# A change to a kernel

A Trainium2 kernel in raw Bass. Each change is traced through the code before it is run; then its result is given, and at the end why.

## The inputs

From the reference program:

~~~python
kernel_name = 'mk_gnn_resnorm_d4_gnn_r32_3aa79d'
~~~

The reference program's inputs, by name, type and shape:

~~~text
x: float32 [3125, 64]
src: int32 [103125]
dst: int32 [103125]
edge_type_8: int32 [103125]
L0_gnn_rel_weight: float32 [8, 4, 64, 64]
L0_gnn_attn_vec: float32 [8, 4, 64]
L0_gnn_rel_emb: float32 [8, 64]
L1_gnn_W: float32 [64, 64]
L1_gnn_b: float32 [64]
L2_gnn_weight: float32 [64, 64]
L2_gnn_bias: float32 [64]
~~~

## The kernel

This version passes the check below. Parts that the changes do not touch are left out, as marked.

~~~python
from contextlib import ExitStack
import concourse.bass as bass
from concourse import mybir
P = 128
F32 = mybir.dt.float32
F16 = mybir.dt.float16
BF16 = mybir.dt.bfloat16
I32 = mybir.dt.int32
ALU = mybir.AluOpType
ACT = mybir.ActivationFunctionType
X = mybir.AxisListType.X
N, D = 3125, 64
E = 103125
R, H = 8, 4
NT = -(-N // P)
FULL = N // P
REST = N - FULL * P
NP = NT * P
# ... lines 19 to 21 left out
WIN = 8
WINS = -(-N // WIN)
BLOCKS = EP // P
PI, PC = 108, 4
ITEMS = PI * PC
COLS = 2 * ITEMS
CELLS = NT * WIN
CI, CC = 108, 12
CITEMS = CI * CC
STEP = 3
ROUND = 4 * STEP
SPAN = ROUND + 1
S = 4
STEPS = COLS // S
BODY = 8
# ... lines 37 to 47 left out
def wait(eng, sem, value):
    eng.wait_ge(sem, value)
    eng.nop(nofuse=True)
def chain(eng, sem, start=0):
    count = [start]
    def step(ins):
        count[0] += 1
        ins.then_inc(sem, 1)
        eng.wait_ge(sem, count[0])
        return ins
# ... lines 58 to 74 stand in the diff
    v(eng.tensor_scalar(n2, n2, 1e-20, None, ALU.max))
    eng.sem_inc(n2_ready, 1)
    eng.wait_ge(norm_ready, k)
    v(eng.tensor_scalar(t, t, 0.1, 1e-10, ALU.mult, ALU.max))
# ... lines 79 to 119 left out
        block = s.block()
        @block.gpsimd
        def _(pool):
            pool.memset(g.ident[:], 0.0).then_inc(filled, 1)
            pool.wait_ge(filled, 1)
            pool.affine_select(out=g.ident[:], in_=g.ident[:], compare_op=ALU.not_equal, fill=1.0, base=0,
                               pattern=[[-1, P]], channel_multiplier=1).then_inc(made, 1)
            pool.iota(g.count[:], [[1, P]], base=0, channel_multiplier=0,
                      allow_small_or_imprecise_dtypes=True).then_inc(made, 1)
            pool.iota(g.count_b[:], [[1, 2 * P]], base=0, channel_multiplier=0,
                      allow_small_or_imprecise_dtypes=True).then_inc(made, 1)
        @block.vector
        def _(dve):
            dve.wait_ge(made, 3)
            dve.tensor_copy(g.ident_b[:], g.ident[:]).then_inc(filled, 1)
            dve.tensor_copy(g.ident_h[:], g.ident[:]).then_inc(filled, 1)
            dve.memset(g.one[:], 1.0).then_inc(filled, 1)
            dve.wait_ge(filled, 4)
def stage_edges(nc, g, src, dst, et):
    with Scope(nc, "stage") as s:
        pad_dst, pad_zero = s.sb("pad_dst", [1, EP - E], I32), s.sb("pad_zero", [1, EP - E], I32)
        filled, stored, x_cleared = s.sem("filled"), s.sem("stored"), s.sem("x_cleared")
        block = s.block()
        @block.vector
        def _(dve):
            dve.memset(pad_dst[:], int(PAD_DST)).then_inc(filled, 1)
            dve.memset(pad_zero[:], 0).then_inc(filled, 1)
            dve.memset(g.x[:], 0.0).then_inc(x_cleared, 1)
        @block.sync
        def _(sp):
            row = lambda a: a.rearrange("(a n) -> a n", a=1)
            for flat, given in ((g.flat_src, src), (g.flat_dst, dst), (g.flat_et, et)):
                sp.dma_start(flat[0:E].rearrange("(a n) -> a n", a=125), given.rearrange("(a n) -> a n", a=125)).then_inc(stored, 16)
            sp.wait_ge(filled, 2)
            for flat, pad in ((g.flat_src, pad_zero), (g.flat_dst, pad_dst), (g.flat_et, pad_zero)):
                sp.dma_start(row(flat[E:EP]), pad[:]).then_inc(stored, 16)
            sp.wait_ge(x_cleared, 1)
            sp.dma_start(g.x[:, 0:FULL, :], g.x_in[0:FULL * P, :].rearrange("(t p) d -> p t d", p=P)).then_inc(stored, 16)
            sp.dma_start(g.x[0:REST, FULL, :], g.x_in[FULL * P:N, :]).then_inc(stored, 16)
            sp.wait_ge(stored, 8 * 16)
def walk(nc, g, s, name, row_len, lanes, cols, tile, tiles, unit):
# ... lines 161 to 172 left out
    with Scope(nc, f"{name}_walk") as w:
        loaded, counted, compared, summed, own = (w.sem(n) for n in ("loaded", "counted", "compared", "summed", "own"))
        block = w.block()
        @block.sync
        def _(sp):
            ends = g.flat_dst.rearrange("(a b n) -> a b n", a=lr, n=row_len)
            sp.dma_start(last[:], ends[:, :, row_len - 1], allow_slow_non_contiguous=True).then_inc(loaded, 16)
        @block.gpsimd
        def _(pool):
            pool.iota(edge[:], [[tile, tiles - 1]], base=tile, channel_multiplier=0,
                      allow_small_or_imprecise_dtypes=True).then_inc(counted, 1)
            pool.iota(number[:], [[lanes, cols]], base=0, channel_multiplier=1,
                      allow_small_or_imprecise_dtypes=True).then_inc(counted, 1)
        @block.tensor
        def _(pe):
            pe.wait_ge(compared, 1)
            for c in range(lc):
                m = pe.matmul(starts[:, 0:tiles - 1], g.ones_b[0:lr, :], below[:, c, :], start=(c == 0), stop=(c == lc - 1))
            m.then_inc(summed, 1)
# ... lines 192 to 215 left out
        block = w.block()
        @block.gpsimd
        def _(pool):
            for flat, out in zip(flats, outs):
                for c in range(cols):
                    pool.indirect_dma_start(
                        out=out[:, c, :], out_offset=None, in_=flat.rearrange("(r n) -> r n", n=row_len),
                        in_offset=bass.IndirectOffsetOnAxis(ap=row_int[:, c:c + 1], axis=0)).then_inc(landed, 16)
            pool.wait_ge(landed, 16 * len(flats) * cols)
        @block.sync
        def _(sp):
            sp.dma_start(tile_dram[0:lanes * cols].rearrange("(c p) -> p c", p=lanes), tile_int[:],
                         allow_slow_non_contiguous=True).then_inc(stored, 16)
            sp.wait_ge(stored, 16)
def items_layer0(nc, g):
    with Scope(nc, "it0") as s:
# ... lines 232 to 236 left out
        turned = [s.ps(f"turned{k}", [P, PC, P]) for k in range(2)]
        with Scope(nc, "it0b") as q:
            own, ready, turn, copied, stored = (q.sem(n) for n in ("own", "ready", "turn", "copied", "stored"))
# ... lines 240 to 277 left out
            def _(sp):
                sp.wait_ge(ready, 1)
                sp.dma_start(g.key_dram[1:1 + ITEMS * PAIR].rearrange("(c p n) -> p c n", c=PC, n=PAIR), key[:]).then_inc(stored, 16)
                ends = g.key_dram[0:2 + ITEMS * PAIR].rearrange("(a n) -> a n", a=1)
                sp.dma_start(ends[:, 0:1], guard[:, 0:1]).then_inc(stored, 16)
                sp.dma_start(ends[:, 1 + ITEMS * PAIR:2 + ITEMS * PAIR], guard[:, 1:2]).then_inc(stored, 16)
                sp.wait_ge(stored, 48)
def node_table(nc, g, attn_vec, xT, factor):
    with Scope(nc, "node") as s:
        av, avT = s.sb("av", [R * H, D]), s.sb("avT", [D, R * H])
        sq = s.sb("sq", [P, NT, D])
# ... lines 289 to 291 left out
        loaded, own, turn, turned, dots, table, stored, n2_ready, norm_ready, ratio_ready, log_ready = (
            s.sem(n) for n in ("loaded", "own", "turn", "turned", "dots", "table", "stored", "n2_ready", "norm_ready",
                               "ratio_ready", "log_ready"))
        block = s.block()
# ... lines 296 to 298 left out
        def _(sp):
            sp.dma_start(av[:], attn_vec.rearrange("r h d -> (r h) d")).then_inc(loaded, 16)
            sp.wait_ge(table, 1)
            sp.dma_start(g.node_dram.rearrange("(t p) d -> p t d", p=P), g.node[:]).then_inc(stored, 16)
            sp.wait_ge(stored, 16)
        @block.tensor
        def _(pe):
            pe.wait_ge(loaded, 16)
            pe.transpose(pv[0:D, 0:R * H], av[:], g.ident[0:R * H, 0:R * H]).then_inc(turn, 1)
            for n, q in enumerate(groups):
                if n >= 2:
                    pe.wait_ge(turned, n)
                for i in range(q, min(q + 4, NT)):
                    m = pe.transpose(px[n % 2][0:D, i - q, :], g.x[:, i, :], g.ident[:])
                m.then_inc(turn, 1)
            pe.wait_ge(turned, 1 + len(groups))
# ... lines 315 to 319 left out
        def _(act):
            atanh_ratio_scalar(act, n2[:], t[:], w1[:], n2_ready, norm_ready, ratio_ready, log_ready, 1)
        @block.vector
        def _(dve):
            v = chain(dve, own)
            dve.wait_ge(turn, 1)
            dve.tensor_copy(avT[:], pv[0:D, 0:R * H]).then_inc(turned, 1)
            for n, q in enumerate(groups):
                dve.wait_ge(turn, n + 2)
                k = min(4, NT - q)
                dve.tensor_copy(xT[:, q:q + k, :], px[n % 2][0:D, 0:k, :]).then_inc(turned, 1)
            v(dve.tensor_copy(g.node[:, :, 0:D], g.x[:]))
            v(dve.tensor_tensor(sq[:], g.x[:], g.x[:], ALU.mult))
            v(dve.tensor_reduce(n2[:], sq[:], X, ALU.add))
            v(dve.tensor_copy(g.node[:, :, D:D + 1], n2[:].unsqueeze(2)))
            dve.wait_ge(dots, 1)
            for b in range(2):
                k = min(half, NT - b * half)
                v(dve.tensor_copy(g.node[:, b * half:b * half + k, D + 1:NODE],
                                  pd[:, b, 0:k * R * H].rearrange("p (t c) -> p t c", t=k)))
            dve.sem_inc(table, 1)
            atanh_ratio_vector(v, dve, n2[:], t[:], w1[:], w2[:], factor[:], n2_ready, norm_ready, ratio_ready, log_ready, 1)
def message_table(nc, g, rel_weight, xT, factor):
# ... lines 343 to 353 stand in the diff
        def _(sp):
            sp.dma_start(w[:], rel_weight.rearrange("r h i o -> i r h o")).then_inc(loaded, 16)
            for i in range(NT):
                b = i % 2
                sp.wait_ge(row_ready, i + 1)
                sp.dma_start(g.msg_dram[i * P * R:(i + 1) * P * R, :].rearrange("(p r) c -> p (r c)", r=R),
                             row[:, b].rearrange("p a c -> p (a c)")).then_inc(row_stored[b], 16)
            sp.wait_ge(row_stored[0], 16 * ((NT + 1) // 2))
            sp.wait_ge(row_stored[1], 16 * (NT // 2))
        @block.tensor
        def _(pe):
# ... lines 365 to 371 stand in the diff
                m.then_inc(product, 1)
        @block.scalar
        def _(act):
            for i in range(NT):
# ... lines 376 to 383 stand in the diff
                act.activation(th[:, b], nrm[:, b], ACT.Tanh, scale=0.1).then_inc(tanh_done, 1)
        @block.vector
# ... lines 386 to 392 stand in the diff
                v(dve.tensor_reduce(m2[:, b], sq[:, b], X, ALU.add))
# ... lines 394 to 399 stand in the diff
                v(dve.tensor_scalar(u[:, b], u[:, b], 1e-06, 0.5, ALU.add, ALU.mult))
                v(dve.reciprocal(lam[:, b], u[:, b]))
                v(dve.reciprocal(coef[:, b], nrm[:, b]))
                v(dve.tensor_tensor(coef[:, b], coef[:, b], th[:, b], ALU.mult))
                v(dve.tensor_scalar(coef[:, b], coef[:, b], f, 10.0, ALU.mult, ALU.mult))
                v(dve.tensor_tensor(coef[:, b], coef[:, b], lam[:, b], ALU.mult))
# ... lines 406 to 412 stand in the diff
    c.first_round = first_round
    c.lane, c.cell = s.sb("lane", [P, 2, STEP, P], BF16), s.sb("cell", [P, 2, STEP, CELLS], BF16)
    c.off = s.sb("off", [P, STEP, P], BF16)
    c.cell_now, c.lane_now = s.sb("cell_now", [P, 2 * ROUND]), s.sb("lane_now", [P, 2 * ROUND])
    c.part = [s.ps(f"counts{k}", [P, 2, 512]) for k in range(2)]
    c.own, c.lane_own, c.lane_ready, c.cell_ready, c.part_ready, c.copied, c.flush_ready, c.flushed = (
        s.sem(n) for n in ("counts_own", "lane_own", "lane_ready", "cell_ready", "counts_ready", "counts_copied",
                           "flush_ready", "flushed"))
    return c
def counts_tensor(pe, c, step, k):
    wait(pe, c.cell_ready, step + 1)
    wait(pe, c.lane_ready, step + 1)
    for j in range(STEP):
        m = pe.matmul(c.part[k][:, j // 2, j % 2 * CELLS:(j % 2 + 1) * CELLS], c.lane[:, k, j, :], c.cell[:, k, j, :],
                      start=True, stop=True)
    m.then_inc(c.part_ready, 1)
# ... lines 429 to 435 stand in the diff
    for j in range(STEP):
        at = k * STEP + j
        m = act.activation(c.off[:, j, :], g.count_b[:, 0:P], ACT.Square, bias=c.lane_now[:, at:at + 1])
    m.then_inc(c.lane_own, 1)
    act.wait_ge(c.lane_own, 2 * k + 2)
    act.activation(c.lane[:, k % 2], c.off[:], ACT.Relu, bias=g.one[:], scale=-1.0).then_inc(c.lane_own, 1)
    act.wait_ge(c.lane_own, 2 * k + 3)
# ... lines 443 to 448 stand in the diff
        wait(act, c.flushed, r * 32 + 16 * q + 16)
        act.copy(g.windows[:, 1 - q, CELLS:].bitcast(F32), g.zeros[:])
    act.copy(g.got[:, k % 4, 0:2 * CELLS], c.part[k % 2][:, 0, 0:2 * CELLS])
    act.copy(g.got[:, k % 4, 2 * CELLS:], c.part[k % 2][:, 1, 0:CELLS]).then_inc(c.copied, 1)
def counts_sync(sp, g, c, last):
    rounds = CITEMS // ROUND // 2
    def flush(n, q, wait_for):
        wait_for(sp, c.flush_ready, n + 1)
        base = sp.value_load(g.base[0:1, bass.ds(n + c.first_round, 1)], min_val=0, max_val=WINS - 1)
# ... lines 458 to 460 left out
    with sp.Fori(0, rounds // 2) as r:
        for q in range(2):
            flush(r * 2 + q, q, wait)
    if last:
        flush(rounds, 0, lambda eng, sem, value: eng.wait_ge(sem, value))
def window_starts(nc, g, items):
    return nc.values_load_multi_w_load_instructions(
        g.starts[0:1, items], engines=[mybir.EngineType.DVE], min_val=0, max_val=ROUND * CELLS,
        skip_runtime_bounds_check_because="from one item to the next the window goes up by at most one")[1]
def counts_vector(nc, dve, g, c, r, k, meanwhile=lambda j: None):
    step, q, two, four = r * BODY + k, k // 4, k % 2, k % 4
    if k == 0:
        c.n = 1
        dve.tensor_copy(c.cell_now[:], g.cell_col[:, bass.ds((r * 2 + c.first_round) * ROUND, 2 * ROUND)]).then_inc(c.own, 1)
    if four == 0:
        c.at = window_starts(nc, g, bass.ds((r * 2 + q + c.first_round) * ROUND, ROUND))
    wait(dve, c.copied, step + 3)
    if four == 0:
        c.n += 1
        dve.tensor_copy(g.windows[:, q, 0:CELLS], g.windows[:, 1 - q, bass.ds(c.at[0], CELLS)]).then_inc(c.own, 1)
    for j in range(STEP):
        i = four * STEP + j
        dve.wait_ge(c.own, c.n)
        to = g.windows[:, q, bass.ds(c.at[i], CELLS)] if i else g.windows[:, q, 0:CELLS]
        c.n += 1
        dve.tensor_tensor(to, to, g.got[:, four, j * CELLS:(j + 1) * CELLS], ALU.add).then_inc(c.own, 1)
        at = k * STEP + j
# ... lines 488 to 498 left out
def counts_vector_last(nc, dve, g, c):
    dve.wait_ge(c.copied, STEPS + 4)
    at = window_starts(nc, g, slice(CITEMS, CITEMS + ROUND))
    dve.tensor_copy(g.windows[:, 0, 0:CELLS], g.windows[:, 1, bass.ds(at[0], CELLS)]).then_inc(c.own, 1)
    for i in range(ROUND):
        dve.wait_ge(c.own, i + 1)
        to = g.windows[:, 0, bass.ds(at[i], CELLS)] if i else g.windows[:, 0, 0:CELLS]
        j = i % STEP
# ... lines 507 to 532 stand in the diff
            step = r * BODY + k
            for free in slot_free:
                wait(pool, free, step + 1)
            if k % 4 == 0:
                pool.tensor_copy(idx[:, k // 4], cols[:, bass.ds(step * S, 4 * S)]).then_inc(idx_ready, 1)
                wait(pool, idx_ready, r * 2 + k // 4 + 1)
            for j in range(S):
                at = k % 4 * S + j
                pool.indirect_dma_start(
                    out=out[:, k % 4, j, :], out_offset=None, in_=table[:, :],
                    in_offset=bass.IndirectOffsetOnAxis(ap=idx[:, k // 4, at:at + 1], axis=0)).then_inc(landed[k % 4], 16)
def edge_products(nc, g, a):
    with Scope(nc, "prod") as s:
# ... lines 546 to 548 left out
        ohT = s.sb("ohT", [P, 2, S, P])
# ... lines 550 to 552 left out
        turned = [s.ps(f"turned{k}", [P, S, P], BF16) for k in range(2)]
        xd = [s.ps(f"xd{k}", [P, S, P]) for k in range(2)]
        landed = [s.sem(f"landed{k}") for k in range(4)]
        idx_ready, slot_free, oh_ready, turn, ohT_ready, xd_ready, sq_taken, own, primed = (
            s.sem(n) for n in ("idx_ready", "slot_free", "oh_ready", "turn", "ohT_ready", "xd_ready", "sq_taken", "own",
                               "primed"))
        tiles = s.sb("tiles", [1, ITEMS + 2], I32)
        c = counts_scope(g, s, 0)
        block = s.block()
        OWN = 8
        @block.sync
        def _(sp):
            sp.dma_start(tiles[:, 0:ITEMS], g.tile0_dram[0:ITEMS].rearrange("(a n) -> a n", a=1)).then_inc(primed, 16)
            sp.wait_ge(primed, 17)
            counts_sync(sp, g, c, False)
        @block.gpsimd
        def _(pool):
            gathers(pool, xs, g.node_dram, g.src_col, idx, idx_ready, (slot_free, sq_taken), landed)
# ... lines 571 to 604 stand in the diff
                    counts_scalar(act, g, c, r, k)
        @block.vector
        def _(dve):
            def one_hot(slot, cols):
                dve.tensor_tensor(oh[:, slot], g.count[:].unsqueeze(1).to_broadcast([P, S, P]),
# ... lines 610 to 623 stand in the diff
                    wait(dve, landed[four], r * 128 + (k // 4) * 64 + 64)
                    dve.wait_ge(own, base + 1)
                    picked = rel[:, two].unsqueeze(3).to_broadcast([P, S, R, H])
                    dve.tensor_tensor(ws[:, two].rearrange("p j (r h) -> p j r h", r=R),
                                      xs[:, four, :, D + 1:NODE].rearrange("p j (r h) -> p j r h", r=R), picked,
                                      ALU.mult).then_inc(own, 1)
                    wait(dve, xd_ready, step + 1)
                    dve.tensor_tensor(prod[:, two], xd[two][:, :, 0:D], xs[:, four, :, 0:D], ALU.mult).then_inc(own, 1)
                    dve.tensor_tensor(wd[:, two].rearrange("p j (r h) -> p j r h", r=R),
# ... lines 633 to 638 left out
                    dve.tensor_reduce(a.gram[:, cols], prod[:, two], X, ALU.add).then_inc(own, 1)
# ... lines 640 to 642 left out
                    dve.tensor_copy(a.d2[:, cols], xd[two][:, :, D]).then_inc(own, 1)
# ... lines 644 to 647 left out
def edge_weights(nc, g, a):
    with Scope(nc, "wts") as s:
        w0, w1, w2, w3 = (s.sb(n, [P, COLS]) for n in ("w0", "w1", "w2", "w3"))
        own, n2_ready, norm_ready, ratio_ready, log_ready = (
            s.sem(n) for n in ("own", "n2_ready", "norm_ready", "ratio_ready", "log_ready"))
        block = s.block()
        G, s2, d2 = a.gram[:], a.s2[:], a.d2[:]
        @block.scalar
        def _(act):
            atanh_ratio_scalar(act, G, w0[:], w1[:], n2_ready, norm_ready, ratio_ready, log_ready, 1)
# ... lines 658 to 685 left out
    with Scope(nc, "scan") as s:
# ... lines 687 to 693 left out
        turned = [s.ps(f"turned{k}", [P, 4, P]) for k in range(2)]
        pe_ends = s.ps("ends_turned", [P, 512])
        loaded, turn, taken, own, ends_ready, endsT, carry_ready, carried, ex_ready, back, backed = (
            s.sem(n) for n in ("loaded", "turn", "taken", "own", "ends_ready", "endsT", "carry_ready", "carried",
                               "ex_ready", "back", "backed"))
        block = s.block()
        @block.sync
        def _(sp):
            for d, k in enumerate((kp, kc, kn)):
                sp.dma_start(k[:], g.key_dram[d:d + PI * SEQ].rearrange("(q n) -> q n", n=SEQ)).then_inc(loaded, 16)
# ... lines 704 to 734 left out
        def _(act):
            act.wait_ge(carry_ready, 3)
            act.activation(sc[:], sc[:], ACT.Exp).then_inc(ex_ready, 1)
        @block.vector
        def _(dve):
# ... lines 740 to 753 left out
            for d, (brk, src, out) in enumerate(((kp, sc, fwd), (kn, fwd, bwd))):
                flip = (lambda t: t) if d == 0 else (lambda t: t[:, ::-1])
# ... lines 756 to 774 left out
            for h in range(H):
                for q in range(0, 8, 4):
                    dve.wait_ge(back, n + 1)
                    out = g.ex[:].rearrange("p (q m) h -> p m q h", m=8)[:, q:q + 4, :, h]
                    dve.tensor_copy(out, turned[n % 2][:, :, 0:PI]).then_inc(backed, 1)
                    n += 1
            dve.wait_ge(backed, n)
def edge_sums(nc, g):
    with Scope(nc, "sums") as s:
# ... lines 784 to 789 left out
        tiles = s.sb("tiles", [1, ITEMS + 4], I32)
        landed = [s.sem(f"landed{k}") for k in range(SLOTS)]
        idx_ready, val_ready, part_ready, primed, own, cleared = (
            s.sem(n) for n in ("idx_ready", "val_ready", "part_ready", "primed", "own", "cleared"))
        c = counts_scope(g, s, CITEMS // ROUND // 2)
        block = s.block()
        @block.sync
        def _(sp):
            sp.wait_ge(cleared, 1)
            sp.dma_start(tiles[:, 4:], g.tile0_dram[0:ITEMS].rearrange("(a n) -> a n", a=1)).then_inc(primed, 16)
            sp.wait_ge(primed, 16)
            counts_sync(sp, g, c, True)
        @block.scalar
        def _(act):
# ... lines 804 to 809 stand in the diff
            gathers(pool, msg, g.msg_dram, g.msg_col, idx, idx_ready, (val_ready,), landed)
        @block.tensor
        def _(pe):
            with pe.Fori(0, STEPS // 2) as r:
                for k in range(2):
                    wait(pe, val_ready, r * 2 + k + SLOTS + 1)
                    for j in range(2):
                        for h in range(2):
                            m = pe.matmul(part[k][:, j, 0:OUTC], oh[:, k, 2 * j + h, :], val[:, k, 2 * j + h, :],
                                          start=(h == 0), stop=(h == 1))
                    m.then_inc(part_ready, 1)
                    counts_tensor(pe, c, r * 2 + k, k)
        @block.vector
        def _(dve):
            def tiles_of(items):
                return nc.values_load_multi_w_load_instructions(
                    tiles[0:1, items], engines=[mybir.EngineType.DVE], min_val=0, max_val=NT - 1,
                    skip_runtime_bounds_check_because="an item's tile is a count of NT - 1 comparisons")[1]
# ... lines 828 to 832 left out
            dve.memset(tiles[:, 0:4], 0).then_inc(cleared, 1)
# ... lines 834 to 837 left out
            m.then_inc(cleared, 1)
            dve.wait_ge(cleared, 2)
# ... lines 840 to 842 left out
            with dve.Fori(0, STEPS // BODY) as r:
                for k in range(BODY):
                    step = r * BODY + k
                    cols = bass.ds(step * S, S)
                    h = k % 2
                    if k % 4 == 0:
                        at = tiles_of(bass.ds((r * BODY + k) * 2, 8))
# ... lines 850 to 862 left out
            at = tiles_of(slice(ITEMS, ITEMS + 4))
# ... lines 864 to 867 left out
def finish_layer0(nc, g):
    with Scope(nc, "fin0") as s:
        TH = NT * H
        sq = s.sb("sq", [P, NT, D])
        sq4 = s.sb("sq4", [P, NT, D])
        h_new = s.sb("h_new", [P, NT, D])
        inv, den, coef, n2, t, w1, w2, f = (s.sb(n, [P, NT, H]) for n in ("inv", "den", "coef", "n2", "t", "w1", "w2", "f"))
        a2, nrm, th = (s.sb(n, [P, NT]) for n in ("a2", "nrm", "th"))
        st = s.sb("st", [P, 2, NT])
        own, n2_ready, norm_ready, ratio_ready, log_ready, a2_ready, root, tanh_done, var_ready, root_ready, shrink_ready = (
            s.sem(n) for n in ("own", "n2_ready", "norm_ready", "ratio_ready", "log_ready", "a2_ready", "root",
                               "tanh_done", "var_ready", "root_ready", "shrink_ready"))
        block = s.block()
        heads = g.sums[:, :, 0:MSG].rearrange("p t (h c) -> p t h c", h=H)
        @block.scalar
        def _(act):
            atanh_ratio_scalar(act, n2[:], t[:], w1[:], n2_ready, norm_ready, ratio_ready, log_ready, 1)
            act.wait_ge(n2_ready, 2)
            act.activation(w1[:], n2[:], ACT.Sqrt).then_inc(shrink_ready, 1)
            act.wait_ge(a2_ready, 1)
            act.activation(nrm[:], a2[:], ACT.Sqrt).then_inc(root, 1)
            act.wait_ge(root, 1)
            act.activation(th[:], nrm[:], ACT.Tanh, scale=0.1).then_inc(tanh_done, 1)
            layer_norm_scalar(act, st, var_ready, root_ready, 1)
# ... lines 892 to 927 left out
def items_matrix(nc, g):
    with Scope(nc, "cmi") as q:
# ... lines 930 to 934 left out
        turned = [q.ps(f"turned{k}", [P, 4, P]) for k in range(2)]
        own, ready, turn, copied, cleared, loaded = (q.sem(n) for n in ("own", "ready", "turn", "copied", "cleared", "loaded"))
        block = q.block()
# ... lines 938 to 941 left out
        def _(sp):
            sp.wait_ge(cleared, 1)
            sp.dma_start(windows[:, ROUND:], g.tile1_dram[0:CITEMS].rearrange("(a n) -> a n", a=1)).then_inc(loaded, 16)
            sp.wait_ge(loaded, 16)
        @block.vector
        def _(dve):
# ... lines 948 to 964 left out
            dve.sem_inc(ready, 1)
            n = 0
            for col in (g.minus_lane_col, g.cell_col):
                for c in range(0, CC, 4):
                    n += 1
                    dve.wait_ge(turn, n)
                    dve.tensor_copy(col[:, c * CI:(c + 4) * CI].rearrange("p (c i) -> p c i", c=4),
                                    turned[(n - 1) % 2][:, :, 0:CI]).then_inc(copied, 1)
            dve.wait_ge(loaded, 16)
# ... lines 974 to 976 left out
            at, off = (a[:].rearrange("a (n i) -> a n i", i=ROUND) for a in (windows, offset))
# ... lines 978 to 981 left out
        def _(pe):
            pe.wait_ge(ready, 1)
            n = 0
            for arr in jobs:
                for c in range(0, CC, 4):
                    if n >= 2:
                        pe.wait_ge(copied, n - 1)
                    for j in range(4):
# ... lines 990 to 1014 stand in the diff
            v(dve.reciprocal(g.per_deg[:], m[:]))
            dve.wait_ge(root, 1)
            v(dve.reciprocal(m[:], r[:]))
            v(dve.scalar_tensor_tensor(g.root_deg[:], deg[:], 0.0, m[:], ALU.is_gt, ALU.mult))
# ... lines 1019 to 1024 stand in the diff
        feat = s.sb("feat", [P, NT, D])
# ... lines 1026 to 1048 stand in the diff
                sp.dma_start(w[:], w_dram[:, :]).then_inc(loaded, 16)
                sp.dma_start(bias[:], b_dram.rearrange("(a n) -> a n", a=1).to_broadcast([P, D])).then_inc(loaded, 16)
                sp.wait_ge(loaded, 32)
            if out is not None:
                sp.wait_ge(stored, 1)
                sp.dma_start(out[0:FULL * P, :].rearrange("(t p) d -> p t d", p=P), g.x[:, 0:FULL, :]).then_inc(loaded, 16)
                sp.dma_start(out[FULL * P:N, :], g.x[0:REST, FULL, :]).then_inc(loaded, 16)
                sp.wait_ge(loaded, 32)
# ... lines 1057 to 1069 stand in the diff
            pe.wait_ge(ready, 1)
            for n, q in enumerate(groups):
                k = min(4, NT - q)
# ... lines 1073 to 1076 left out
                m.then_inc(turn, 1)
                pe.wait_ge(turned, n + 1)
                for i in range(k):
                    m = pe.matmul(pw[:, i, :], xT[:, i, :], w[:], start=True, stop=True)
                m.then_inc(turn, 1)
        def times_w_vector(dve, out):
            for n, q in enumerate(groups):
                k = min(4, NT - q)
                dve.wait_ge(turn, 2 * n + 1)
                dve.tensor_copy(xT[:, 0:k, :], px[0:D, 0:k, :]).then_inc(turned, 1)
                dve.wait_ge(turn, 2 * n + 2)
# ... lines 1088 to 1090 left out
        def _(pe):
# ... lines 1092 to 1095 left out
            if not reverse:
                for j in range(NT):
                    if j >= 2:
                        pe.wait_ge(taken, j - 1)
                    for i in range(NT):
                        m = pe.matmul(pc[j % 2][:, 0:3 * D], g.matrix[:, j * P:(j + 1) * P, i],
# ... lines 1102 to 1124 stand in the diff
            if has_w and not pre:
                times_w_tensor(pe, agg)
        @block.vector
        def _(dve):
            v = chain(dve, own)
            if pre:
                dve.sem_inc(ready, 1)
# ... lines 1132 to 1135 left out
            for b in range(3):
                v(dve.tensor_copy(parts[:, :, b, :], feat[:]))
                if b < 2:
# ... lines 1139 to 1144 stand in the diff
            v(dve.tensor_tensor(agg[:], agg[:], bc(scale_out), ALU.mult))
            if has_w and not pre:
                dve.sem_inc(ready, 1)
                times_w_vector(dve, agg)
            if has_w:
                v(dve.tensor_tensor(agg[:], agg[:], bias[:].unsqueeze(1).to_broadcast([P, NT, D]), ALU.add))
# ... lines 1151 to 1158 left out
def build(nc, x, src, dst, edge_type_8, rel_weight, attn_vec, rel_emb, W1, b1, W2, b2, out):
# ... lines 1160 to 1166 left out
    g.matrix_dram = dram("matrix", [P, WINS - 1 + ROUND, CELLS], F16)
    g.tile0_dram, g.tile1_dram = dram("tiles0", [ITEMS], I32), dram("tiles1", [CITEMS], I32)
    with Scope(nc, "g") as s:
        g.ident, g.ident_b, g.ident_h = s.sb("ident", [P, P]), s.sb("ident_b", [P, P], BF16), s.sb("ident_h", [P, P], F16)
        g.count, g.one, g.ones_b = s.sb("count", [P, P]), s.sb("one", [P, 1]), s.sb("ones_b", [P, P], BF16)
# ... lines 1172 to 1177 left out
        items = Scope(nc, "items")
        g.minus_lane_col, g.cell_col = items.sb("minus_lane_col", [P, CITEMS]), items.sb("cell_col", [P, CITEMS])
        g.starts, g.base = items.sb("starts", [1, CITEMS + ROUND], I32), items.sb("base", [1, CITEMS // ROUND + 1], I32)
        g.windows, g.got = items.sb("windows", [P, 2, SPAN * CELLS], F16), items.sb("got", [P, 4, STEP * CELLS], F16)
        g.zeros = items.sb("zeros", [P, ROUND * CELLS // 2])
# ... lines 1183 to 1189 stand in the diff
                g.node = n0.sb("node", [P, NT, NODE])
                with Scope(nc, "l0t") as t0:
                    xT, factor = t0.sb("xT", [D, NT, P]), t0.sb("factor", [P, NT])
                    node_table(nc, g, attn_vec, xT, factor)
                    message_table(nc, g, rel_weight, xT, factor)
                with Scope(nc, "l0a") as a0:
                    a = Shared()
                    a.s2, a.d2, a.gram = (a0.sb(n, [P, COLS]) for n in ("s2", "d2", "gram"))
                    a.ps, a.pd = a0.sb("ps", [P, COLS, H]), a0.sb("pd", [P, COLS, H])
                    edge_products(nc, g, a)
                    edge_weights(nc, g, a)
            g.sums = l0.sb("sums", [P, NT, OUTC])
            edge_sums(nc, g)
            finish_layer0(nc, g)
        items.__exit__(None, None, None)
        with Scope(nc, "m") as m:
# ... lines 1206 to 1212 stand in the diff
            graph_layer(nc, g, "mean3", False, False, g.per_deg[:, deg_out], g.per_deg[:, deg_in], None, None, False, out)
_INS = ["x", "src", "dst", "edge_type_8", "L0_gnn_rel_weight", "L0_gnn_attn_vec", "L0_gnn_rel_emb", "L1_gnn_W",
        "L1_gnn_b", "L2_gnn_weight", "L2_gnn_bias"]
def kernel(**inputs):
# ... lines 1217 to 1222 left out
    for name in _INS:
        a = _np.ascontiguousarray(inputs[name])
        arrays[f"in_{name}"] = a
        args.append(nc.dram_tensor(f"in_{name}", a.shape, _mybir.dt.from_np(a.dtype), kind="ExternalInput").ap())
    args.append(nc.dram_tensor("out_0", (N, D), F32, kind="ExternalOutput").ap())
# ... lines 1228 to 1230 left out
~~~

## The check

Each version is built for the chip and then run in the instruction-level simulator with its race detector on. The run must end, and the outputs must be finite and agree with the reference within bounds. A version can fail by a data race, a semaphore race, a deadlock, NaN or inf, wrong values, a read of memory that it has not written, or a refusal by the build. The simulator fills memory that was never written with NaN and refuses most reads of bytes that still belong to an earlier tile. The race detector takes semaphore waits and drains, with what follows from them, as order. Queue order serves between TensorE's matmuls and transposes, except in the row-tile case below; on another engine it does not order a compute instruction's write after an earlier compute instruction's read, whatever the distance. It also counts as data races, when nothing orders them, two engines on one PSUM bank and 32-partition quadrant, reads included; two matmuls from different row tiles of one tiling mode into one bank and quadrant; and two Pool instructions in which different Q7 cores both read or both write the same 16 partitions, the cores being counted from each operand's start partition. A wait on an engine's compute instruction covers its earlier compute instructions. Most reads of SBUF or PSUM bytes last written under another tensor's name are refused, padding included.

## Change 1, to the kernel above

~~~diff
--- before.py
+++ after.py
@@ -58,17 +58,20 @@
     return step
 class Scope:
     def __init__(self, nc, name):
-        self.nc, self.name, self.ctx = nc, name, ExitStack()
+        self.nc, self.name, self.ctx, self.sems = nc, name, ExitStack(), []
     def __enter__(self):
         return self
     def __exit__(self, *a):
-        return self.ctx.__exit__(*a)
+        self.ctx.__exit__(*a)
+        if self.sems:
+            self.nc.clear_and_free_semaphores(self.sems)
     def sb(self, name, shape, dt=F32):
         return self.ctx.enter_context(self.nc.sbuf_tensor(f"{self.name}_{name}", shape, dt))
     def ps(self, name, shape, dt=F32):
         return self.ctx.enter_context(self.nc.psum_tensor(f"{self.name}_{name}", shape, dt))
     def sem(self, name):
-        return self.ctx.enter_context(self.nc.semaphore(f"{self.name}_{name}"))
+        self.sems.append(self.nc.alloc_semaphore(name=f"{self.name}_{name}"))
+        return self.sems[-1]
     def block(self):
         return self.ctx.enter_context(self.nc.Block())
 def atanh_ratio_vector(v, eng, n2, t, w1, w2, out, n2_ready, norm_ready, ratio_ready, log_ready, k):
@@ -343,11 +346,11 @@
     with Scope(nc, "msg") as s:
         w = s.sb("w", [D, R, H, D])
         m2, nrm, th, u, lam, coef = (s.sb(n, [P, 2, R * H]) for n in ("m2", "nrm", "th", "u", "lam", "coef"))
-        sq = s.sb("sq", [P, 2, R * H, D])
+        sq, m = s.sb("sq", [P, 2, R * H, D]), s.sb("m", [P, 2, R * H, D])
         row = s.sb("row", [P, 2, R * H, HEAD])
         pm = [s.ps(f"pm{k}", [P, R * H, D]) for k in range(2)]
-        loaded, own, product, squared, m2_ready, root, tanh_done, row_ready = (
-            s.sem(n) for n in ("loaded", "own", "product", "squared", "m2_ready", "root", "tanh_done", "row_ready"))
+        loaded, own, product, squared, moved, m2_ready, root, tanh_done, row_ready = (
+            s.sem(n) for n in ("loaded", "own", "product", "squared", "moved", "m2_ready", "root", "tanh_done", "row_ready"))
         row_stored = [s.sem(f"row_stored{b}") for b in range(2)]
         block = s.block()
         @block.sync
@@ -365,7 +368,7 @@
             pe.wait_ge(loaded, 16)
             for i in range(NT):
                 if i >= 2:
-                    pe.wait_ge(row_ready, i - 1)
+                    pe.wait_ge(moved, i - 1)
                 for q in range(R // 2):
                     m = pe.matmul(pm[i % 2][:, q * 2 * H:(q + 1) * 2 * H, :].rearrange("p a d -> p (a d)"), xT[:, i, :],
                                   w[:, 2 * q:2 * q + 2].rearrange("i r h o -> i (r h o)"), start=True, stop=True)
@@ -376,8 +379,11 @@
                 b = i % 2
                 act.wait_ge(product, i + 1)
                 if i >= 2:
+                    act.wait_ge(m2_ready, i - 1)
+                act.activation(sq[:, b], pm[b][:], ACT.Square).then_inc(squared, 1)
+                if i >= 2:
                     act.wait_ge(row_ready, i - 1)
-                act.activation(sq[:, b], pm[b][:], ACT.Square).then_inc(squared, 1)
+                act.copy(m[:, b], pm[b][:]).then_inc(moved, 1)
                 act.wait_ge(m2_ready, i + 1)
                 act.activation(nrm[:, b], m2[:, b], ACT.Sqrt).then_inc(root, 1)
                 act.wait_ge(root, i + 1)
@@ -386,7 +392,7 @@
         def _(dve):
             v = chain(dve, own)
             v(dve.memset(row[:, :, :, D + 1:HEAD], 1.0))
-            for i in range(NT):
+            def norms(i):
                 b = i % 2
                 f = factor[:, i:i + 1]
                 dve.wait_ge(squared, i + 1)
@@ -394,6 +400,12 @@
                 v(dve.tensor_scalar(m2[:, b], m2[:, b], f, f, ALU.mult, ALU.mult))
                 v(dve.tensor_scalar(m2[:, b], m2[:, b], 1e-20, None, ALU.max))
                 dve.sem_inc(m2_ready, 1)
+            norms(0)
+            for i in range(NT):
+                b = i % 2
+                f = factor[:, i:i + 1]
+                if i + 1 < NT:
+                    norms(i + 1)
                 dve.wait_ge(tanh_done, i + 1)
                 v(dve.tensor_tensor(u[:, b], th[:, b], th[:, b], ALU.mult))
                 v(dve.tensor_scalar(u[:, b], u[:, b], -1.0, 1.0, ALU.mult, ALU.add))
@@ -406,7 +418,7 @@
                 if i >= 2:
                     dve.wait_ge(row_stored[b], 16 * (i // 2))
                 v(dve.tensor_copy(row[:, b, :, D:D + 1], lam[:, b].unsqueeze(2)))
-                v(dve.tensor_tensor(row[:, b, :, 0:D], pm[b][:], coef[:, b].unsqueeze(2).to_broadcast([P, R * H, D]), ALU.mult))
+                v(dve.tensor_tensor(row[:, b, :, 0:D], m[:, b], coef[:, b].unsqueeze(2).to_broadcast([P, R * H, D]), ALU.mult))
                 dve.sem_inc(row_ready, 1)
 def counts_scope(g, s, first_round):
     c = Shared()
@@ -429,7 +441,7 @@
 def counts_scalar_prime(act, c):
     act.sem_inc(c.copied, 4)
     act.sem_inc(c.flushed, 16)
-def counts_scalar(act, g, c, r, k):
+def lanes_scalar(act, g, c, r, k):
     if k == 0:
         act.copy(c.lane_now[:], g.minus_lane_col[:, bass.ds((r * 2 + c.first_round) * ROUND, 2 * ROUND)]).then_inc(c.lane_own, 1)
         act.wait_ge(c.lane_own, 1)
@@ -443,6 +455,7 @@
     act.sem_inc(c.lane_ready, 1)
     if k == BODY - 1:
         act.sem_clear(c.lane_own)
+def counts_scalar(act, g, c, r, k):
     wait(act, c.part_ready, r * BODY + k + 1)
     if k % 4 == 2:
         q = k // 4
@@ -507,26 +520,6 @@
         dve.tensor_tensor(to, to, g.got[:, i // STEP, j * CELLS:(j + 1) * CELLS], ALU.add).then_inc(c.own, 1)
     dve.wait_ge(c.own, ROUND + 1)
     dve.sem_inc(c.flush_ready, 1)
-def load_matrix(nc, g):
-    with Scope(nc, "load") as s:
-        loaded, cleared = s.sem("loaded"), s.sem("cleared")
-        block = s.block()
-        cuts = [WINS * k // 8 for k in range(9)]
-        def load(eng, which):
-            for k in which:
-                eng.dma_start(g.matrix[:, cuts[k] * WIN:cuts[k + 1] * WIN].rearrange("p n t -> p (n t)"),
-                              g.matrix_dram[:, cuts[k]:cuts[k + 1], :].rearrange("p w c -> p (w c)")).then_inc(loaded, 16)
-            eng.wait_ge(loaded, 16 * 8)
-        @block.vector
-        def _(dve):
-            dve.memset(g.matrix[:, WINS * WIN:], 0.0).then_inc(cleared, 1)
-            dve.wait_ge(cleared, 1)
-        @block.sync
-        def _(sp):
-            load(sp, range(0, 4))
-        @block.scalar
-        def _(act):
-            load(act, range(4, 8))
 def gathers(pool, out, table, cols, idx, idx_ready, slot_free, landed):
     with pool.Fori(0, STEPS // BODY) as r:
         for k in range(BODY):
@@ -571,34 +564,47 @@
         @block.tensor
         def _(pe):
             pe.wait_ge(primed, 17)
-            def targets(step, slot, wait_for):
-                wait_for(pe, oh_ready, step + 1)
+            def turn_one_hots(slot):
                 for j in range(S):
                     m = pe.transpose(turned[slot][:, j, :], oh[:, slot, j, :], g.ident_b[:])
                 m.then_inc(turn, 1)
-                wait_for(pe, ohT_ready, step + 1)
+            def targets(slot, at):
                 for j in range(2):
-                    tile = pe.value_load(tiles[0:1, bass.ds(step * 2 + j, 1)], min_val=0, max_val=NT - 1)
                     for h in range(2):
                         m = pe.matmul(xd[slot][:, 2 * j + h, 0:NODE], ohT[:, slot, 2 * j + h, :],
-                                      g.node[:, bass.ds(tile, 1), :].rearrange("p a d -> p (a d)"), start=True, stop=True)
+                                      g.node[:, bass.ds(at[j], 1), :].rearrange("p a d -> p (a d)"), start=True, stop=True)
                 m.then_inc(xd_ready, 1)
-            targets(0, 0, lambda eng, sem, value: eng.wait_ge(sem, value))
+            def tiles_of(items):
+                return nc.values_load_multi_w_load_instructions(
+                    tiles[0:1, items], engines=[mybir.EngineType.PE], min_val=0, max_val=NT - 1,
+                    skip_runtime_bounds_check_because="an item's tile is a count of NT - 1 comparisons")[1]
+            for k in range(2):
+                pe.wait_ge(oh_ready, k + 1)
+                turn_one_hots(k)
+            pe.wait_ge(ohT_ready, 1)
+            targets(0, tiles_of(slice(0, 2)))
             with pe.Fori(0, STEPS // 2) as r:
+                at = tiles_of(bass.ds(r * 4 + 2, 4))
                 for k in range(2):
-                    targets(r * 2 + k + 1, 1 - k, wait)
-                    counts_tensor(pe, c, r * 2 + k, k)
+                    step = r * 2 + k
+                    wait(pe, oh_ready, step + 3)
+                    turn_one_hots(k)
+                    wait(pe, ohT_ready, step + 2)
+                    targets(1 - k, at[2 * k:2 * k + 2])
+                    counts_tensor(pe, c, step, k)
         @block.scalar
         def _(act):
             counts_scalar_prime(act, c)
             act.sem_inc(sq_taken, 4)
-            act.wait_ge(turn, 1)
-            act.copy(ohT[:, 0], turned[0][:]).then_inc(ohT_ready, 1)
+            for k in range(2):
+                act.wait_ge(turn, k + 1)
+                act.copy(ohT[:, k], turned[k][:]).then_inc(ohT_ready, 1)
             with act.Fori(0, STEPS // BODY) as r:
                 for k in range(BODY):
                     step = r * BODY + k
-                    two = (k + 1) % 2
-                    wait(act, turn, step + 2)
+                    two = k % 2
+                    lanes_scalar(act, g, c, r, k)
+                    wait(act, turn, step + 3)
                     act.copy(ohT[:, two], turned[two][:]).then_inc(ohT_ready, 1)
                     wait(act, landed[k % 4], r * 128 + (k // 4) * 64 + 64)
                     act.copy(a.s2[:, bass.ds(step * S, S)], xs[:, k % 4, :, D]).then_inc(sq_taken, 1)
@@ -610,14 +616,16 @@
                                   g.lane_col[:, cols].unsqueeze(2).to_broadcast([P, S, P]), ALU.is_equal).then_inc(oh_ready, 1)
             dve.memset(tiles[:, ITEMS:], 0).then_inc(primed, 1)
             dve.sem_inc(slot_free, 4)
-            one_hot(0, slice(0, S))
+            for k in range(2):
+                one_hot(k, slice(k * S, (k + 1) * S))
+            dve.wait_ge(turn, 1)
             with dve.Fori(0, STEPS // BODY) as r:
                 for k in range(BODY):
                     step = r * BODY + k
                     two, four = k % 2, k % 4
                     base = k * OWN
                     cols = bass.ds(step * S, S)
-                    one_hot(1 - two, bass.ds(step * S + S, S))
+                    one_hot(two, bass.ds(step * S + 2 * S, S))
                     dve.tensor_tensor(rel[:, two], g.count[:, 0:R].unsqueeze(1).to_broadcast([P, S, R]),
                                       g.et_col[:, cols].unsqueeze(2).to_broadcast([P, S, R]), ALU.is_equal).then_inc(own, 1)
                     counts_vector(nc, dve, g, c, r, k)
@@ -804,6 +812,7 @@
             counts_scalar_prime(act, c)
             with act.Fori(0, STEPS // BODY) as r:
                 for k in range(BODY):
+                    lanes_scalar(act, g, c, r, k)
                     counts_scalar(act, g, c, r, k)
         @block.gpsimd
         def _(pool):
@@ -990,25 +999,47 @@
                         m = pe.transpose(turned[n % 2][:, j, 0:CI], arr[:, c + j, :], g.ident[0:CI, 0:CI])
                     m.then_inc(turn, 1)
                     n += 1
-def out_degrees(nc, g):
-    with Scope(nc, "deg") as s:
+def load_matrix(nc, g):
+    with Scope(nc, "load") as s:
+        CHUNKS = 10
+        BY_VECTOR = 13
+        cuts = [WINS * k // CHUNKS * WIN for k in range(CHUNKS + 1)]
+        sums = s.sb("sums", [P, CHUNKS, NT])
         deg, m, r = s.sb("deg", [P, 2, NT]), s.sb("m", [P, 2, NT]), s.sb("r", [P, 2, NT])
-        own, ready, root, summed = s.sem("own"), s.sem("ready"), s.sem("root"), s.sem("summed")
-        junk = s.sb("junk", [P, NP], F16)
+        junk = s.sb("junk", [P, cuts[-1] - cuts[-2] + WIN], F16)
+        loaded = [s.sem(f"loaded{k}") for k in range(CHUNKS)]
+        own, summed, cleared, ready, root = (s.sem(n) for n in ("own", "summed", "cleared", "ready", "root"))
         block = s.block()
-        BY_VECTOR = 13
+        @block.sync
+        def _(sp):
+            for k in range(CHUNKS):
+                sp.dma_start(g.matrix[:, cuts[k]:cuts[k + 1]].rearrange("p n t -> p (n t)"),
+                             g.matrix_dram[:, cuts[k] // WIN:cuts[k + 1] // WIN, :].rearrange("p w c -> p (w c)")).then_inc(loaded[k], 16)
+            for k in range(CHUNKS):
+                sp.wait_ge(loaded[k], 16)
         @block.scalar
         def _(act):
-            for i in range(BY_VECTOR, NT):
-                act.activation(junk[:], g.matrix[:, :, i], ACT.Copy, accum_out=deg[:, 0, i:i + 1]).then_inc(summed, 1)
-                act.wait_ge(summed, i + 1 - BY_VECTOR)
+            n = 0
+            for k in range(CHUNKS):
+                act.wait_ge(loaded[k], 16)
+                for i in range(BY_VECTOR, NT):
+                    act.activation(junk[:, 0:cuts[k + 1] - cuts[k]], g.matrix[:, cuts[k]:cuts[k + 1], i], ACT.Copy,
+                                   accum_out=sums[:, k, i:i + 1]).then_inc(summed, 1)
+                    n += 1
+                    act.wait_ge(summed, n)
             act.wait_ge(ready, 1)
             act.activation(r[:], m[:], ACT.Sqrt).then_inc(root, 1)
         @block.vector
         def _(dve):
             v = chain(dve, own)
-            v(dve.tensor_reduce(deg[:, 0, 0:BY_VECTOR], g.matrix[:, :, 0:BY_VECTOR].rearrange("p n t -> p t n"), X, ALU.add))
-            dve.wait_ge(summed, NT - BY_VECTOR)
+            dve.memset(g.matrix[:, WINS * WIN:], 0.0).then_inc(cleared, 1)
+            dve.wait_ge(cleared, 1)
+            for k in range(CHUNKS):
+                dve.wait_ge(loaded[k], 16)
+                v(dve.tensor_reduce(sums[:, k, 0:BY_VECTOR], g.matrix[:, cuts[k]:cuts[k + 1], 0:BY_VECTOR].rearrange("p n t -> p t n"),
+                                    X, ALU.add))
+            dve.wait_ge(summed, CHUNKS * (NT - BY_VECTOR))
+            v(dve.tensor_reduce(deg[:, 0, :], sums[:].rearrange("p k t -> p t k"), X, ALU.add))
             v(dve.tensor_copy(deg[:, 1, :], g.deg_in[:]))
             v(dve.tensor_scalar(m[:], deg[:], 1.0, None, ALU.max))
             dve.sem_inc(ready, 1)
@@ -1019,6 +1050,7 @@
 def graph_layer(nc, g, name, pre, reverse, scale_in, scale_out, w_dram, b_dram, relu, out=None):
     with Scope(nc, name) as s:
         has_w = w_dram is not None
+        TURN = 5
         w = s.sb("w", [D, D])
         bias = s.sb("bias", [P, D])
         xT = s.sb("xT", [D, 4, P])
@@ -1026,23 +1058,24 @@
         parts = s.sb("parts", [P, NT, 3, D], BF16)
         agg = feat
         st = g.st
-        flip = s.sb("flip", [P, 2, 8, P], F16)
+        flip = s.sb("flip", [P, 3, TURN, P], F16)
         px = s.ps("px", [P, 4, P])
         pw = s.ps("pw", [P, 4, D])
         pc = [s.ps(f"pc{k}", [P, 512]) for k in range(2)]
-        pt = [s.ps(f"pt{k}", [P, 8, P], F16) for k in range(2)]
+        pt = [s.ps(f"pt{k}", [P, 8, P], F16) for k in range(3)]
         loaded, own, parts_ready, summed, taken, var_ready, root_ready = (
             s.sem(n) for n in ("loaded", "own", "parts_ready", "summed", "taken", "var_ready", "root_ready"))
         if has_w:
             ready, turn, turned, multiplied = (s.sem(n) for n in ("ready", "turn", "turned", "multiplied"))
         if reverse:
-            flipped, flip_turn = s.sem("flipped"), s.sem("flip_turn")
+            flipped, flip_turn = [s.sem(f"flipped{k}") for k in range(2)], s.sem("flip_turn")
         if out is not None:
             stored = s.sem("stored")
         block = s.block()
         bc = lambda a: a.unsqueeze(2).to_broadcast([P, NT, D])
         groups = list(range(0, NT, 4))
-        jgroups = list(range(0, NT, 8))
+        jgroups = list(range(0, NT, TURN))
+        steps = [(i, q) for i in range(NT) for q in jgroups]
         @block.sync
         def _(sp):
             if has_w:
@@ -1057,13 +1090,10 @@
         @block.scalar
         def _(act):
             if reverse:
-                n = 0
-                for i in range(NT):
-                    for q in jgroups:
-                        k = min(8, NT - q)
-                        act.wait_ge(flip_turn, n + 1)
-                        act.copy(flip[:, n % 2, 0:k, :], pt[n % 2][:, 0:k, :]).then_inc(flipped, 1)
-                        n += 1
+                for n in range(0, len(steps), 2):
+                    k = min(TURN, NT - steps[n][1])
+                    act.wait_ge(flip_turn, n + 1)
+                    act.copy(flip[:, n % 3, 0:k, :], pt[n % 3][:, 0:k, :]).then_inc(flipped[0], 1)
             layer_norm_scalar(act, st, var_ready, root_ready, 1)
         def times_w_tensor(pe, src):
             pe.wait_ge(loaded, 32)
@@ -1102,23 +1132,23 @@
                                       parts[:, i].rearrange("p a d -> p (a d)"), start=(i == 0), stop=(i == NT - 1))
                     m.then_inc(summed, 1)
             else:
-                steps = [(i, q) for i in range(NT) for q in jgroups]
                 def turn_group(n):
                     i, q = steps[n]
-                    if n >= 2:
-                        pe.wait_ge(flipped, n - 1)
-                    for j in range(q, min(q + 8, NT)):
-                        m = pe.transpose(pt[n % 2][:, j - q, :], g.matrix[:, j * P:(j + 1) * P, i], g.ident_h[:])
+                    if n >= 3:
+                        pe.wait_ge(flipped[(n - 3) % 2], (n - 3) // 2 + 1)
+                    for j in range(q, min(q + TURN, NT)):
+                        m = pe.transpose(pt[n % 3][:, j - q, :], g.matrix[:, j * P:(j + 1) * P, i], g.ident_h[:])
                     m.then_inc(flip_turn, 1)
                 turn_group(0)
+                turn_group(1)
                 for n, (i, q) in enumerate(steps):
-                    if n + 1 < len(steps):
-                        turn_group(n + 1)
-                    pe.wait_ge(flipped, n + 1)
+                    if n + 2 < len(steps):
+                        turn_group(n + 2)
+                    pe.wait_ge(flipped[n % 2], n // 2 + 1)
                     if q == 0 and i >= 2:
                         pe.wait_ge(taken, i - 1)
-                    for j in range(q, min(q + 8, NT)):
-                        m = pe.matmul(pc[i % 2][:, 0:3 * D], flip[:, n % 2, j - q, :],
+                    for j in range(q, min(q + TURN, NT)):
+                        m = pe.matmul(pc[i % 2][:, 0:3 * D], flip[:, n % 3, j - q, :],
                                       parts[:, j].rearrange("p a d -> p (a d)"), start=(j == 0), stop=(j == NT - 1))
                     if q == jgroups[-1]:
                         m.then_inc(summed, 1)
@@ -1139,6 +1169,12 @@
                     v(dve.tensor_tensor(feat[:], feat[:], parts[:, :, b, :], ALU.subtract))
             dve.sem_inc(parts_ready, 1)
             for j in range(NT):
+                if reverse:
+                    for n, (i, q) in enumerate(steps):
+                        if i == j and n % 2:
+                            k = min(TURN, NT - q)
+                            dve.wait_ge(flip_turn, n + 1)
+                            dve.tensor_copy(flip[:, n % 3, 0:k, :], pt[n % 3][:, 0:k, :]).then_inc(flipped[1], 1)
                 dve.wait_ge(summed, j + 1)
                 dve.tensor_reduce(agg[:, j, :], pc[j % 2][:, 0:3 * D].rearrange("p (b d) -> p d b", b=3), X, ALU.add).then_inc(taken, 1)
             dve.wait_ge(taken, NT)
@@ -1183,7 +1219,7 @@
         items_matrix(nc, g)
         with Scope(nc, "l0") as l0:
             g.src_col, g.msg_col = (l0.sb(n, [P, COLS], I32) for n in ("src_col", "msg_col"))
-            g.lane_col, g.et_col = l0.sb("lane_col", [P, COLS + 4]), l0.sb("et_col", [P, COLS])
+            g.lane_col, g.et_col = l0.sb("lane_col", [P, COLS + 2 * S]), l0.sb("et_col", [P, COLS])
             items_layer0(nc, g)
             g.ex = l0.sb("ex", [P, COLS, H])
             with Scope(nc, "l0n") as n0:
@@ -1206,7 +1242,6 @@
             g.st = m.sb("st", [P, 2, NT])
             g.matrix = m.sb("matrix", [P, NP, NT], F16)
             load_matrix(nc, g)
-            out_degrees(nc, g)
             deg_out, deg_in = 0, 1
             graph_layer(nc, g, "conv1", True, False, g.root_deg[:, deg_out], g.root_deg[:, deg_in], W1, b1, False)
             graph_layer(nc, g, "conv2", False, True, g.root_deg[:, deg_out], g.root_deg[:, deg_out], W2, b2, True)
~~~

### Trace

1. The hunks in order.
- `Scope`: semaphores come from `alloc_semaphore` and are cleared as one list after `ctx.__exit__`.
- `message_table`: new SBUF `m` and semaphore `moved`. ScalarE copies `pm` out, and VectorE runs `norms` one tile ahead.
- `counts_scalar` is split into `lanes_scalar` and the rest; `edge_sums` calls both.
- The old `load_matrix` and `out_degrees` become one chunked `load_matrix`.
- `edge_products`: one-hots, transposes and `ohT` run two steps ahead. Tile numbers are loaded four at a time. `lane_col` grows by 4 columns.
- `graph_layer`: `TURN = 5`, three `pt` and `flip` slots, and copies shared by ScalarE (even n) and VectorE (odd n).

2. Scope. Is a semaphore cleared while an engine may still use it? `block()` is entered in the same `ctx`, so the block closes inside `self.ctx.__exit__(*a)` and the clear comes after that. `items` has no semaphores and `if self.sems` skips it. Whether `clear_and_free_semaphores` orders the clear before the next scope's first increment is library code that is not printed. It remains a small open risk.

3. `message_table`, `sq` and `m`. At i=2, ScalarE waits `m2_ready` 1, so norms(0) has finished reducing `sq[0]`; Square may then overwrite it. The copy to `m[0]` waits `row_ready` 1, after VectorE's product from `m[0]` at i=0. At i=24 the values are 23 and 23, with the same meaning. TensorE waits `moved` i-1. The copy comes after Square on ScalarE, and a wait covers earlier instructions, so both readers of `pm[i-2]` are done. VectorE no longer reads `pm`. Its product reads `m[:, b]` after `tanh_done` i+1, which is later on ScalarE than the copy.

4. `message_table`, `m2`, `nrm` and progress. norms(i+1) writes the `m2` slot that the Sqrt of i-1 read; VectorE waited `tanh_done` i one trip earlier. `nrm` of i+2 is written after `m2_ready` i+3, from norms(i+2) in trip i+1, after the chained reads of trip i. Progress: norms(1) needs Square(1), which follows tanh(0), which needs `m2_ready` 1 from norms(0). At i=2 the copy needs `row_ready` 1, and trip 0 ends without it. There is no cycle. The `m` in the TensorE function is local to it; ScalarE and VectorE see the SBUF tensor. `m` costs 2·32·64·4 = 16 KiB, well within space at that point.

5. `lanes_scalar`. Is `lane[k%2]` rewritten under a matmul? At step s ScalarE has already waited `part_ready` s, in `counts_scalar` of step s-1, and the slot was last read at s-2. `sem_clear(c.lane_own)` stays behind ScalarE's own waits. Both loops call lanes before counts, so TensorE's wait on `lane_ready` s+1 does not depend on `part_ready` s+1.

6. `edge_products`, `oh`. VectorE at step s overwrites slot s%2 for s+2. The transposes of step s must be done. For s=0, `dve.wait_ge(turn, 1)` closes it. For s=1, VectorE has waited `xd_ready` 1, and `targets(0)` follows both prologue transposes. For s=2, `xd_ready` 2 is `targets(1)` in trip 0, after the transposes of step 2. For s=215, `xd_ready` 215 follows the transposes of step 215 in step 213. Every case is ordered.

7. `ohT` and `xd`. ScalarE at step s writes `ohT[s%2]` after `turn` s+3. Those transposes are issued after `targets(s)`, and matmuls complete in order, so the slot's readers are done. `targets(s+1)` writes the `xd` slot that VectorE read at s-1. TensorE has waited `oh_ready` s+3, whose one-hot follows all of VectorE's step s-1. Totals: `oh_ready`, `turn` and `ohT_ready` each reach 218; the last waits are 218, 218 and 217.

8. `turned`. The transposes of s+2 go to `turned[k]` while ScalarE may still copy s+1 from `turned[1-k]`; formerly `ohT_ready` made these alternate. Is this one bank? Each tensor is 4·128·2 = 1024 bytes, so two would fit one 2 KiB bank if packed. The prior `graph_layer` gives evidence: `px` is 2 KiB, `pw` is 1 KiB, then come `pc` and `pt`. Byte packing would put `pt0` and `pt1` across a shared bank, while ScalarE read one and TensorE wrote the other in the passing version. So plain packing is excluded. Pairing two halves into one bank is not excluded by any printed line. With a bank each, the scope uses 2 + 2 + 4 = 8 banks and fits. This is the main doubt.

9. Tile numbers and padding. `bass.ds(r * 4 + 2, 4)` at r=107 covers 430 to 433; `tiles` has 434 entries, with the last two memset. `at[2*k:2*k+2]` equals old index 2(step+1)+j. `lane_col` at step 215 reads 868 to 871, within 872. Who writes columns 864 to 871 is in left-out lines of `items_layer0`; not resolvable here.

10. Progress in `edge_products`. TensorE in step s needs `oh_ready` s+3 (VectorE step s start), `ohT_ready` s+2 (ScalarE step s-1), then lane and cell of step s. VectorE step s needs `copied` s+3 with a prime of 4, so ScalarE through s-2. No cycle appears.

11. `load_matrix`. WINS = 391, so cuts run 0, 312, 624, ..., 2808, 3128. The last chunk is 320 rows and `junk` has 328; no other chunk exceeds 320. Both DMA sides hold (windows)·200 elements. Each chunk has its own `loaded[k]`, so no wait mixes DMAs. ScalarE makes 10·12 = 120 sums and VectorE waits 120. `sums` is fully written, columns 0–12 by VectorE and 13–24 by ScalarE. The memset tail was zero in the old total, so the degree is unchanged. Matrix use in `graph_layer` begins after this block closes.

12. `graph_layer` reverse: 125 steps. `turn_group(3)` waits `flipped[0]` 1, copy 0; `turn_group(4)` waits `flipped[1]` 1, copy 1; `turn_group(124)` waits `flipped[1]` 61, copy 121. So each `pt` slot is free. Copy n+3 into `flip[n%3]` waits `flip_turn` n+4, issued in trip n+1 after matmul n. VectorE copies its odd steps of group j before `summed` j+1, which matches TensorE's need; `taken` i-1 still guards `pc`. `pt` is a full 2 KiB each, so three slots use three banks: 1+1+2+3 = 7 with px, pw and pc. `flip` shrinks from 4096 to 3840 bytes.

13. Weighing. All traced orders close. The riskiest new access is the transpose into `turned[k]` beside ScalarE's copy of the other slot. Reuse within a slot is closed by `wait(pe, ohT_ready, step + 2)` of the preceding step; bank separation rests on the allocation. A bank conflict would be the first fault if the two halves share a bank, then an unwritten `lane_col` tail. The forecast is a pass, with that doubt.

Verdict before the run: it passes the check (chance of passing: 69 in 100).

### Result

The version failed with a semaphore race.

~~~text
SemaphoreRace: SP (I-89) increments semaphore 101:stage_stored from 0 to 16 but is not ordered after Pool (I-80), which cleared it: on hardware the increment may land before that and be discarded.
~~~

## Trying a fix

Step 2 left this open: Pool's I-80 is the clear made by `clear_and_free_semaphores` as a scope exits, and SP's I-89 raises reused semaphore 101, `stage_stored`, unordered after it. An all-engine barrier after the clear in `Scope.__exit__` covers every scope.

~~~diff
--- before.py
+++ after.py
@@ -66,4 +66,5 @@
         if self.sems:
             self.nc.clear_and_free_semaphores(self.sems)
+            self.nc.all_engine_barrier()
     def sb(self, name, shape, dt=F32):
         return self.ctx.enter_context(self.nc.sbuf_tensor(f"{self.name}_{name}", shape, dt))
~~~

Pool reaches the barrier only behind its clear, and SP cannot start the next block before it, so the increment from 0 to 16 follows the clear; nested scopes get the same order. The list clear stays. No SBUF, PSUM or semaphore count of the kernel's own changes. The early stop may have hidden the doubts of steps 8 and 9: the banks of `turned` and the tail of `lane_col`. These weigh more than the added barriers. Chance of passing: 82 in 100.

The patched version passed the check.

The run confirms that the race is gone and that no second fault stood behind it in the simulator; the patched version was not run on a chip. The patch cures the fault and keeps the list clear. It gives up the overlap of engines between one scope's clear and the code after it, and the barrier behind the last scope orders nothing that follows. `Scope.block` could perhaps hold the barrier instead, before `self.nc.Block()`; that was not run, and it rests on no left-out line raising a semaphore outside a block.

## Why change 1 failed

An increment of a reused semaphore must be ordered after the clear; this rule comes from the message. The Trainium skill's page "Trainium Architecture — The Big Picture" adds that engines run in parallel and synchronize only through semaphores, so Pool's clear alone holds no other queue. Before the change, `self.nc.semaphore(...)` was entered in `ctx`, and that release passed. On a chip a discarded increment would leave `sp.wait_ge(stored, 8 * 16)` short and hang the kernel; not run.

The trace in hindsight. Step 2 went wrong in its weighing. It settled whether a clear might come while an engine "may still use" the semaphore, then named the right question, whether the clear is ordered "before the next scope's first increment", only to leave it as "a small open risk". Step 13 dropped it, claimed that "All traced orders close" and ranked the banks of `turned` first.

The printed code showed the danger: the clear follows the closing of the block, no barrier is printed after it, and `stage_edges` starts with an SP DMA increment that waits on nothing. The earlier pass said nothing about the new path, which clears and frees through another call.

The doubts of steps 8 and 9, about the banks and the tail of `lane_col`, are answered in the simulator: the patched version keeps those lines and passes.

To carry over. When a change adds a semaphore clear and frees the numbers for reuse, check both sides: the old waits and increments must come before the clear, and every first new increment by another engine, those of DMAs included, must be ordered after it, by a barrier or by waits that lead from the clear.
